# A change to a kernel

A Trainium2 kernel in raw Bass. Each change is traced through the code before it is run; then its result is given, and at the end why.

## The inputs

From the reference program:

~~~python
kernel_name = 'mk_decoder_preln_d2_seqx_r8_722e11'
~~~

The reference program's inputs, by name, type and shape:

~~~text
x: float32 [2, 512, 128]
ctx_1024: float32 [2, 77, 128]
mask_BxSxS2_ik1: int32 [2, 512, 77]
L0_attn_w_qkv: float32 [384, 128]
L0_attn_w_out: float32 [128, 128]
L0_attn_b_out: float32 [128]
L0_attn_norm_g: float32 [1, 16, 1, 1]
L0_attn_norm_b: float32 [1, 16, 1, 1]
L0_xattn_gamma_media: float32 [128]
L0_xattn_beta_media: float32 [128]
L0_xattn_gamma_lat: float32 [128]
L0_xattn_beta_lat: float32 [128]
L0_xattn_Wq: float32 [128, 1024]
L0_xattn_bq: float32 [1024]
L0_xattn_Wkv: float32 [128, 2048]
L0_xattn_bkv: float32 [2048]
L0_xattn_Wo: float32 [1024, 128]
L0_xattn_bo: float32 [128]
L0_ffn_alpha: float32 []
L0_ffn_w_gate: float32 [128, 8]
L0_ffn_b_gate: float32 [8]
L0_ffn_W1m: float32 [128, 512]
L0_ffn_b1m: float32 [512]
L0_ffn_W2m: float32 [512, 128]
L0_ffn_b2m: float32 [128]
L0_ffn_W1e: float32 [8, 128, 512]
L0_ffn_b1e: float32 [8, 512]
L0_ffn_W2e: float32 [8, 512, 128]
L0_ffn_b2e: float32 [8, 128]
L1_attn_Wq: float32 [128, 1024]
L1_attn_bq: float32 [1024]
L1_attn_Wkv: float32 [128, 256]
L1_attn_bkv: float32 [256]
L1_attn_Wo: float32 [1024, 128]
L1_xattn_Wq: float32 [128, 128]
L1_xattn_bq: float32 [128]
L1_xattn_Wk: float32 [128, 128]
L1_xattn_bk: float32 [128]
L1_xattn_Wv: float32 [128, 128]
L1_xattn_bv: float32 [128]
L1_xattn_ln_gamma: float32 [128]
L1_xattn_ln_beta: float32 [128]
L1_ffn_router_w: float32 [8, 128]
L1_ffn_router_b: float32 [8]
L1_ffn_lang_w: float32 [4, 128]
L1_ffn_lang_b: float32 [4]
L1_ffn_w1: float32 [8, 128, 512]
L1_ffn_b1: float32 [8, 512]
L1_ffn_w2: float32 [8, 512, 128]
L1_ffn_b2: float32 [8, 128]
~~~

## The kernel

This version passes the check below. Parts that the changes do not touch are left out, as marked.

~~~python
from contextlib import ExitStack
import numpy as np
import concourse.bass as bass
from concourse import mybir
P = 128
B = 2
S = 512
NT = S // P
C = 77
H = 8
HA = 16
HID = 512
SX = 592
PAD = SX - S - C
# ... lines 15 to 29 left out
AX = mybir.AxisListType.X
# ... lines 31 to 36 left out
COLS, N_COLS = offsets([
    ("norm_b", 1), ("gamma_media", 1), ("beta_media", 1), ("gamma_lat", 1), ("beta_lat", 1),
    ("X_bq", H), ("X_bv", H), ("F_b1m", NM), ("D_bq", H), ("D_bk", 1), ("D_bv", 1),
    ("E_bq", 1), ("E_bk", 1)])
ROWS, N_ROWS = offsets([
# ... lines 42 to 45 left out
CONSTS, N_CONSTS = offsets([
    ("ident", P), ("blocks", 2 * P), ("head_sum", HA), ("causal", P), ("iota", NE), ("ones", 1), ("peT", S)])
LN_ORDER = ["A0", "A1", "X0", "X1", "F0", "F1", "D0", "D1", "E0", "M0", "E1", "M1"]
W_A_BIAS, W_A, W_X_BIAS, W_X, W_F_BIAS, W_F, W_D, W_E_BETA, W_E = range(1, 10)
READ_BY_LN = {"X": W_A, "F": W_X, "D": W_F, "E": W_D, "M": W_E}
# ... lines 51 to 53 left out
def late_chain(b):
    return [[("stats", "E", b)], [("hat", "E", b)], [("turnx", "E", b)], [("E_q", b)], [("E_s", b)], [("E_exp", b)],
            [("E_t", b)], [("E_o", b)], [("E_ln", b)], [("stats", "M", b)], [("hat", "M", b)], [("turnx", "M", b)],
            [("split", "M", b), ("M_router", b)], [("M_lang", b)], [("M_best", b)], [("M_gates", b)], [("M_b2", b)]]
# ... lines 58 to 67 stand in the diff
    ("chunk", 5), ("split", "F", 1), ("F_gate", 1), *chunks(6, 10), ("F_split", 1, 0), ("chunk", 10),
    ("F_split", 1, 1), ("chunk", 11), ("F_out", 0), ("chunk", 12), ("stats", "D", 0), ("chunk", 13), ("hat", "D", 0),
    ("chunk", 14), ("turnx", "D", 0), ("chunk", 15), ("split", "D", 0), ("chunk", 16), ("keys", "D", 0),
    ("chunk", 17), ("values", 0), ("queries", 16), ("chunk", 18), ("chunk", 19), ("queries", 17), ("chunk", 20), ("chunk", 21),
    ("scores", 16, 0), ("chunk", 22), ("scores", 16, 1), ("chunk", 23), ("scores", 16, 2), ("scores", 16, 3)]
late_d = late_chain(0)
D_LATE = {
    16: [[("F_out", 1)], [], []], 17: [[("stats", "D", 1)], [], []], 18: [[("hat", "D", 1)], [], []],
    19: [[("turnx", "D", 1)], [], []], 20: [[("split", "D", 1)], [], []], 21: [[("keys", "D", 1)], [], []],
# ... lines 77 to 80 left out
D_FILL = [[("hidden", 0)], [("hidden", 1)], [("chunk", 0)], [("chunk", 1)]]
# ... lines 82 to 84 left out
for n in M_PAIRS:
    M_ITEMS += [("pair", n), *(late_d[16] if n == 2 else []), *M_LATE.get(n, [])]
def follow(do, items):
    for name, *args in items:
        if name in do:
            do[name](*args)
def build(nc, t):
    ctx = ExitStack()
    with ctx:
        def sb(name, shape, dt=F32):
            return ctx.enter_context(nc.sbuf_tensor(name, shape, dt))
        def sem(name):
            return ctx.enter_context(nc.semaphore(name))
        KB2 = 2048
        base = (nc.sbuf_base + 63) // 64 * 64
        prob_bytes = NT * SX * 4
# ... lines 101 to 103 left out
        XW_AT = EXP_AT + 8 * KB2
        W_AT = XW_AT + 8 * KB2
# ... lines 106 to 109 left out
        cols, rows, consts = sb("cols", [P, N_COLS]), sb("rows", [P, N_ROWS]), sb("consts", [P, N_CONSTS])
        x = [sb(f"x{b}", [P, NT, P]) for b in range(B)]
        ctx_tok, ctxT = sb("ctx_tok", [C, B, P]), sb("ctxT", [P, B, C])
        mask = at("mask", [P, B, NT, C], LATE_AT, I32)
        A_wqkvT, A_woutT = sb("A_wqkvT", [P, 3 * P]), sb("A_woutT", [P, P])
        X_WqT, X_WkT, X_WvT, X_Wo = (at(f"X_W{n}", [P, H, P], XW_AT + i * 2 * KB2)
# ... lines 116 to 128 left out
        def col(name, n=1, at=0):
            return cols[:, COLS[name] + at:COLS[name] + at + n]
# ... lines 131 to 134 left out
        def flat(ap):
            return ap.rearrange("p a b -> p (a b)")
# ... lines 137 to 143 left out
        xT = [sb(f"xT{b}", [P, SX]) for b in range(B)]
# ... lines 145 to 154 left out
        X_A, X_V = (at(n, [P, H, P], W_AT + i * 2 * KB2) for i, n in enumerate(("X_A", "X_V")))
        X_r0, X_bias = sb("X_r0", [P, H]), sb("X_bias", [P, P])
# ... lines 157 to 162 left out
        q_hi, q_lo = ([sb(f"q_{n}{p}", [P, S], F32R) for p in range(2)] for n in ("hi", "lo"))
        q_full = [sb(f"q_full{p}", [P, S]) for p in range(2)]
        probs = [sb(f"probs{p}", [P, NT, SX]) for p in range(2)]
        pT_hi, pT_lo = ([at(f"pT_{n}{k}", [P, S], PT_AT + (2 * k + m) * KB2, F32R) for k in range(NT + 1)]
                        for m, n in enumerate(("hi", "lo")))
        pT = [at(f"pT{k}", [P, S], PT_AT + 2 * k * KB2) for k in range(NT)]
        uT = [sb(f"uT{p}", [P, S]) for p in range(2)]
# ... lines 170 to 177 left out
        h_full = [sb(f"h_full{i}", [P, S]) for i in range(4)]
# ... lines 179 to 184 left out
        e_lim = sb("e_lim", [P, B * NT * C])
        e_tmp = at("e_tmp", [P, B * NT * C], LATE_AT + 2560)
        e_kT, e_v = sb("e_kT", [P, B, C]), sb("e_v", [C, B, P])
        e_qT, e_on, e_og = (at(f"e_{n}", [P, NT, P], LATE_AT + i * KB2) for i, n in enumerate(("qT", "on", "og")))
        e_pT = at("e_pT", [C, S], LATE_AT + 3 * KB2)
        e_s, e_p = (at(f"e_{n}", [P, NT, C], LATE_AT + 4 * KB2 + i * 1280) for i, n in enumerate("sp"))
# ... lines 191 to 200 left out
        m_s, m_g0, m_g1 = (sb(n, [P, B, NT]) for n in ("m_s", "m_g0", "m_g1"))
        m_oh, m_og = sb("m_oh", [P, B, 2, NT, NE]), sb("m_og", [P, B, 2, NT, NE])
        gates = [sb(f"gates{b}", [P, NT, NE]) for b in range(B)]
# ... lines 204 to 210 stand in the diff
                   "E1": 6, "M1": 6}
        GATE_BANK, K_BANK, V_BANK, LATE_BANK = (6, 5), (7, 3), (5, 3), (3, 6)
        ld = {n: sem(f"ld_{n}") for n in (
            "ident", "consts", "cols", "rows", "rows2", "x0", "x1", "ctx", "ctxT", "mask", "A_wqkvT", "A_woutT", "X_Wqk",
            "X_Wvo", "F_W", "D_W", "E_W", "M_W", "M_b1")}
        x_written = [sem(f"x_written{b}") for b in range(B)]
        (ln_bn, ln_stats, ln_eps, ln_rstd, ln_hat, ln_mm, ln_xT, z_hi_s, z_split) = (
            sem(n) for n in ("ln_bn", "ln_stats", "ln_eps", "ln_rstd", "ln_hat", "ln_mm", "ln_xT", "z_hi",
                             "z_split"))
        fills, a_mask_ready, f_alpha = sem("fills"), sem("a_mask_ready"), sem("f_alpha")
        (a_q_mm, a_kv_mm, a_q, a_kv_lo, a_kv_hi, a_g_mm, a_g, a_v_mm, a_vsum, a_gq_mm, a_t1, a_n2_mm, a_n2, a_norm,
         a_rnorm, a_o_mm, a_o, a_oT_mm, a_oT, a_y_mm) = (sem("a_" + n) for n in (
             "q_mm", "kv_mm", "q", "kv_lo", "kv_hi", "g_mm", "g", "v_mm", "vsum", "gq_mm", "t1", "n2_mm", "n2", "norm",
             "rnorm", "o_mm", "o", "oT_mm", "oT", "y_mm"))
        (c_bn_s, c_stats, c_eps, c_rstd_s, c_hat_s, c_mm, c_zT, c_tok_s, c_tok_ready) = (sem("c_" + n) for n in (
# ... lines 226 to 232 stand in the diff
        w_hi_s, w_ready, r_mm, q_first, q_hi_s, q_ready = (sem(n) for n in (
            "w_hi", "w_ready", "r_mm", "q_first", "q_hi", "q_ready"))
        s_mm, max_ready, exp_done, denom_ready, rdenom_ready, probs_ready = (sem(n) for n in (
            "s_mm", "max_ready", "exp_done", "denom_ready", "rdenom_ready", "probs_ready"))
        t_mm, pT_hi_s, pT_lo_s, pT_act, pT_dve, v_mm, u_ready, o_mm = (sem(n) for n in (
            "t_mm", "pT_hi", "pT_lo", "pT_act", "pT_dve", "v_mm", "u_ready", "o_mm"))
        h_mm, h_gelu, y_mm = (sem(n) for n in ("h_mm", "h_gelu", "y_mm"))
        ws_hi, ws_ready = sem("ws_hi"), sem("ws_ready")
        y_added, b2_added = sem("y_added"), sem("b2_added")
        (f_mean, f_lg_mm, f_pick, f_idx_s, f_nmax_s, f_exp, f_w2,
         f_bias_s) = (sem("f_" + n) for n in (
             "mean", "lg_mm", "pick", "idx", "nmax", "exp", "w2",
             "bias"))
        f_ld = [[sem(f"f_ld{b}{k}") for k in range(2)] for b in range(B)]
        (e_lim_s, e_kv_mm, e_k_s, e_v_s, e_q_mm, e_q, e_s_mm, e_max, e_exp, e_t_mm, e_pT_s,
         e_o_mm, e_norm, e_st, e_eps, e_r) = (sem("e_" + n) for n in (
             "lim", "kv_mm", "k", "v", "q_mm", "q", "s_mm", "max", "exp", "t_mm", "pT",
             "o_mm", "norm", "st", "eps", "r"))
        (m_lg_mm, m_chain, m_lexp, m_exp, m_gates, m_gT_mm, m_gT, m_b_mm) = (
            sem("m_" + n) for n in ("lg_mm", "chain", "lexp", "exp", "gates", "gT_mm", "gT", "b_mm"))
        m_raw = [sem(f"m_raw{i}") for i in range(2)]
        m_w2_ld = sem("m_w2_ld")
        stored = sem("stored")
        def ln_index(stage, b):
            return LN_ORDER.index(f"{stage}{b}")
        def z_index(stage, b):
            return len([n for n in LN_ORDER[:ln_index(stage, b)] if n[0] not in "AE"])
        def v_index(kind, b):
            return (0 if kind == "X" else B) + b
        HEADS = B * H
        class Head:
            def __init__(self, g):
                self.g, self.kind = g, "X" if g < HEADS else "D"
                self.b, self.h, self.p = g // H % B, g % H, g % 2
                self.chunks = NT + 1 if self.kind == "X" else NT
                self.c0 = self.chunks * g if self.kind == "X" else HEADS * (NT + 1) + NT * (g - HEADS)
            def chunk(self, k):
                return k if self.kind == "X" else NT - 1 - k
            def keys(self, i):
                return SX if self.kind == "X" else (i + 1) * P
            def sum_groups(self):
                return [(0, 1), (1, 2), (2, 3), (3, 4)] if self.kind == "X" else [(0, 1), (1, 2), (2, 4)]
# ... lines 275 to 283 left out
        def _(sp):
            def load(dst, src, s):
                sp.dma_start(dst, src).then_inc(s, 16)
# ... lines 287 to 336 left out
        def _(pool):
# ... lines 338 to 348 left out
            def add_row(b, r, stage):
                pool.wait_ge(ln_hat, ln_index(stage, b) + 1)
                g.tensor_tensor(x[b][:], x[b][:], r.unsqueeze(1).to_broadcast((P, NT, P)),
                                ALU.add).then_inc(x_written[b], 1)
            def context_tokens():
# ... lines 354 to 365 left out
                g.tensor_tensor(flat(c_lo[:]), flat(c_tok[:]), flat(c_hi[:]), ALU.subtract).then_inc(c_tok_ready, 1)
            def split_w(gh):
                hd = Head(gh)
                if gh >= 2:
                    pool.wait_ge(r_mm, gh - 1)
                g.tensor_tensor(w_hi[hd.p][:], hd.weights(), const("ones", 1).to_broadcast((P, P)),
                                ALU.mult).then_inc(w_hi_s, 1)
                pool.wait_ge(w_hi_s, gh + 1)
                g.tensor_tensor(w_lo[hd.p][:], hd.weights(), w_hi[hd.p][:], ALU.subtract).then_inc(w_ready, 1)
            def split_q(gh):
                p = gh % 2
                pool.wait_ge(q_hi_s, gh + 1)
                g.tensor_tensor(q_lo[p][:], q_full[p][:], q_hi[p][:], ALU.subtract).then_inc(q_ready, 1)
# ... lines 379 to 412 left out
            def f_gate(b):
                pool.wait_ge(ln_xT, ln_index("F", b) + 1)
                g.tensor_scalar(mean_bc[:, b, :], xsum[:, b:b + 1].to_broadcast((P, P)), 1.0 / S, 1.0,
# ... lines 416 to 427 left out
            def x_bias():
                pool.wait_ge(w_bias, 1)
                for b in range(B):
                    add_row(b, X_bias[:], "X")
                g.tensor_copy(ident_bf[:], ident).then_inc(bf_ready, 1)
                g.tensor_copy(causal_bf[:], const("causal", P)).then_inc(bf_ready, 1)
            do = {"stats": norm, "F_main": f_main, "F_gate": f_gate, "F_split": f_split, "X_bias": x_bias,
                  "E_o": e_o_piece, "E_s": e_beta}
            norm("A", 0)
            norm("A", 1)
            pool.wait_ge(ld["rows"], 16)
            for b in range(B):
# ... lines 440 to 452 stand in the diff
            split_w(2)
            for j in range(NT):
                normalise(0, j)
            for gh in range(HEADS):
                if gh + 3 < HEADS + 2:
                    if gh + 3 >= HEADS:
                        pool.wait_ge(ld["D_W"], 3 * 16)
                    split_w(gh + 3)
                follow(do, X_LATE.get(gh, []))
# ... lines 462 to 464 left out
            def f_queries(gh):
                split_q(gh)
                if gh == HEADS:
                    split_w(HEADS + 2)
            do["queries"] = f_queries
            do["scores"] = normalise
            follow(do, F_ITEMS)
            for gh in range(HEADS, 2 * HEADS):
                more = gh + 1 < 2 * HEADS
                start, middle, end = D_LATE.get(gh, [[], [], []])
                if gh + 3 < 2 * HEADS:
                    split_w(gh + 3)
# ... lines 477 to 491 left out
        def _(act):
            a = nc.scalar
            def turnx(stage, b):
                act.wait_ge(ln_mm, ln_index(stage, b) + 1)
                src = bank[TR_BANK[f"{stage}{b}"]]
# ... lines 497 to 504 stand in the diff
                    a.copy(dst, src).then_inc(ln_xT, 1)
            def tokens(b):
                act.wait_ge(tok_mm, b + 1)
                a.copy(flat(tok_hi[b][:]), bank[X_U]).then_inc(tok_hi_s, 1)
            def f_gate(b):
# ... lines 510 to 512 left out
            def gelu(g, src, func, bias):
# ... lines 514 to 516 left out
                a.activation(h_full[g % 4][:], src, func, bias=bias).then_inc(h_gelu, 1)
            def f_gelu(n):
                if n >= F_CHUNKS:
                    return
                b, k = F_UNITS[n // NM]
                m = n % NM
                if k is None:
                    bias = col("F_b1m", 1, m)
                else:
                    if m == 0:
                        act.wait_ge(f_ld[b][k], 4 * 16)
                    bias = F_b1e[b][k][:, m:m + 1]
                gelu(n, bank[F_H[n % 2]], ACT.Gelu_apprx_tanh, bias)
            def m_gelu(n):
                gelu(F_CHUNKS + n, bank[M_H[n % 2]], ACT.Gelu, M_b1[:, n % (NE * NM):n % (NE * NM) + 1])
            def e_q_piece(b):
                act.wait_ge(e_q_mm, b + 1)
                a.activation(flat(e_qT[:]), bank[LATE_BANK[b]], ACT.Identity, bias=col("E_bq")).then_inc(e_q, 1)
# ... lines 535 to 540 left out
            def e_t_piece(b):
                act.wait_ge(e_t_mm, b + 1)
                a.copy(e_pT[:], bank[LATE_BANK[b]][0:C, :]).then_inc(e_pT_s, 1)
# ... lines 544 to 549 left out
            def m_gates_piece(b):
                act.wait_ge(m_gT_mm, b + 1)
                a.copy(gT[b][:], bank[LATE_BANK[b]][0:NE, :]).then_inc(m_gT, 1)
# ... lines 553 to 565 stand in the diff
            def a_root(b):
                act.wait_ge(a_n2, b + 1)
                a.activation(norm1[:, b], norm2[:, b], ACT.Sqrt).then_inc(a_norm, 1)
            def a_turned(b):
                act.wait_ge(a_oT_mm, b + 1)
                act.wait_ge(a_vsum, b + 1)
                a.activation(t1[b][:], bank[4 * b], ACT.Identity, bias=vsum[:, b:b + 1]).then_inc(a_oT, 1)
            turnx("A", 0)
            a_keys(0)
            turnx("A", 1)
            a_root(0)
            for i in range(2):
# ... lines 578 to 592 stand in the diff
                hd = Head(gh)
                act.wait_ge(r_mm, gh + 1)
                if gh >= 2:
# ... lines 596 to 602 stand in the diff
                act.wait_ge(max_ready, gh * NT + j + 1)
                if gh >= 2:
                    act.wait_ge(t_mm, Head(gh - 1).c0)
                if hd.kind == "X":
                    src = psum[:, X_S[j % 2][0]:X_S[j % 2][1] + 1, 0:SX // 2]
                    dst = probs[hd.p][:, i, :].rearrange("p (a n) -> p a n", a=2)
                else:
                    src, dst = bank[D_S[j % 2]][:, 0:hd.keys(i)], probs[hd.p][:, i, 0:hd.keys(i)]
                a.activation(dst, src, ACT.Exp, bias=neg_max[:, hd.p, i:i + 1],
                             accum_out=sums[:, hd.p, i:i + 1]).then_inc(exp_done, 1)
            def x_turned_hi(gh, k):
# ... lines 614 to 617 left out
                n = C if k == NT else P
                a.copy(pT_hi[k][0:n, :], bank[X_T[k % 2]][0:n, :]).then_inc(pT_hi_s, 1)
            def d_query_hi(gh):
                act.wait_ge(q_first, gh - HEADS + 1)
                act.wait_ge(s_mm, (gh - 1) * NT)
                a.copy(q_hi[gh % 2][:], q_full[gh % 2][:]).then_inc(q_hi_s, 1)
            def d_turned(gh, k):
# ... lines 625 to 627 left out
                lo = hd.chunk(k) * P
                a.copy(pT[k][:, lo:S], bank[D_T[k % 2]][:, lo:S]).then_inc(pT_act, 1)
            def weighted(gh):
# ... lines 631 to 634 left out
                a.copy(uT[hd.p][:], bank[X_U if hd.kind == "X" else D_U]).then_inc(u_ready, 1)
            x_query_hi(0)
            a_root(1)
# ... lines 638 to 650 stand in the diff
                    weighted(gh - 1)
                x_turned_hi(gh, 0)
                x_turned_hi(gh, 1)
                follow(do, X_LATE.get(gh, []))
# ... lines 655 to 661 left out
                if gh + 2 < HEADS:
                    x_query_hi(gh + 2)
            weighted(HEADS - 1)
            follow(do, X_FILL[4])
            do["scores"], do["queries"] = exp_scores, d_query_hi
            follow(do, F_ITEMS)
            do["hidden"], do["chunk"] = m_gelu, lambda n: m_gelu(n + 2)
            act.wait_ge(ld["M_b1"], 16)
            for gh in range(HEADS, 2 * HEADS):
                more = gh + 1 < 2 * HEADS
                start, middle, end = D_LATE.get(gh, [[], [], []])
# ... lines 673 to 692 left out
        def _(dve):
# ... lines 694 to 707 left out
            def ln_hat_of(stage, b):
                dve.wait_ge(ln_rstd, ln_index(stage, b) + 1)
# ... lines 710 to 713 left out
            def split_z(stage, b):
                n = z_index(stage, b)
                dve.wait_ge(ln_xT, ln_index(stage, b) + 1)
                v.tensor_copy(z_hi[b][:], xT[b][:, 0:S]).then_inc(z_hi_s, 1)
                dve.wait_ge(z_hi_s, n + 1)
                v.tensor_tensor(z_lo[b][:], xT[b][:, 0:S], z_hi[b][:], ALU.subtract).then_inc(z_split, 1)
            def keys(kind, b):
                n = v_index(kind, b)
                full, size = xT[b][:], SX
                if kind == "D":
                    full, size = flat(xhat[b][:]), S
                    dve.wait_ge(d_k_mm, b + 1)
                    v.scalar_tensor_tensor(full, bank[K_BANK[b]], col("D_bk"), const("peT", S), ALU.add,
                                           ALU.add).then_inc(d_k_full, 1)
                    dve.wait_ge(d_k_full, b + 1)
                    v.tensor_scalar(k_hi[b][:, 0:size], full, SCALE, None, ALU.mult).then_inc(k_hi_s, 1)
                dve.wait_ge(k_hi_s, n + 1)
                v.scalar_tensor_tensor(k_lo[b][:, 0:size], full, SCALE, k_hi[b][:, 0:size], ALU.mult,
                                       ALU.subtract).then_inc(keys_ready, 1)
            def values_of(b):
                dve.wait_ge(d_v_mm, b + 1)
                v.tensor_tensor(values[b][:], tiled(bank[V_BANK[b]]),
                                row("D_bv").unsqueeze(1).to_broadcast((P, NT, P)), ALU.add).then_inc(d_v_ready, 1)
            def tokens(b):
                dve.wait_ge(tok_hi_s, b + 1)
                v.tensor_tensor(flat(tok_lo[b][:]), bank[X_U], flat(tok_hi[b][:]), ALU.subtract).then_inc(tok_ready, 1)
            def f_gate(b):
# ... lines 741 to 769 left out
            def e_s_piece(b):
                dve.wait_ge(e_s_mm, b + 1)
                v.tensor_tensor(flat(e_s[:]), bank[LATE_BANK[b]][:, 0:NT * C],
                                e_lim[:, b * NT * C:(b + 1) * NT * C], ALU.min).then_inc(e_norm, 1)
# ... lines 774 to 805 left out
            def m_router(b):
# ... lines 807 to 809 left out
                then(v.tensor_tensor(m_lg[b][:],
                                     bank[LATE_BANK[b]][:, 0:NT * (NE + NL)].rearrange("p (n e) -> p n e", n=NT),
                                     row("M_bias", NE + NL).unsqueeze(1).to_broadcast((P, NT, NE + NL)), ALU.add))
                then(v.tensor_reduce(m_lmax[:, b], lang, AX, ALU.max))
                then(v.tensor_tensor(m_ld[:, b], lang, m_lmax[:, b].unsqueeze(2).to_broadcast(tiles), ALU.subtract))
            def m_lang(b):
# ... lines 816 to 819 left out
                then(v.tensor_tensor(m_lp[:, b, :, 0:NL], m_le[:, b], m_lr[:, b].unsqueeze(2).to_broadcast(tiles),
# ... lines 821 to 833 left out
            def m_best(b):
# ... lines 835 to 839 left out
                for k, gk in enumerate((m_g0, m_g1)):
                    then(v.tensor_tensor(m_oh[:, b, k], const("iota", NE).unsqueeze(1).to_broadcast((P, NT, NE)),
                                         m_idxf[:, b, :, k:k + 1].to_broadcast((P, NT, NE)), ALU.is_equal))
                    then(v.tensor_tensor(m_og[:, b, k], m_oh[:, b, k],
                                         gk[:, b].unsqueeze(2).to_broadcast((P, NT, NE)), ALU.mult))
                assert done[0] == M_CHAIN * (b + 1)
                v.tensor_tensor(gates[b][:], m_og[:, b, 0], m_og[:, b, 1], ALU.add).then_inc(m_gates, 1)
            def x_add(kind, b):
                bias, _ = W_OF[kind]
                dve.wait_ge(o_mm, (HEADS if kind == "D" else 0) + H * (b + 1))
                dve.wait_ge(x_written[b], bias)
                v.tensor_tensor(x[b][:], tiled(bank[X_W if kind == "X" else D_W_BANK]), x[b][:],
                                ALU.add).then_inc(x_written[b], 1)
            def m_b2(b):
                dve.wait_ge(m_b_mm, b + 1)
                v.tensor_tensor(x[b][:], tiled(bank[LATE_BANK[b]]), x[b][:], ALU.add).then_inc(b2_added, 1)
# ... lines 856 to 862 stand in the diff
                dve.wait_ge(r_mm, gh + 1)
                dve.wait_ge(q_ready, gh - 1)
                v.scalar_tensor_tensor(q_full[hd.p][:], bank[D_R], col("D_bq", 1, hd.h), const("peT", S), ALU.add,
                                       ALU.add).then_inc(q_first, 1)
            def max_scores(gh, j):
                hd, i = Head(gh), ORDER[j]
                dve.wait_ge(s_mm, gh * NT + j + 1)
                if hd.kind == "X":
                    scores, axes = psum[:, X_S[j % 2][0]:X_S[j % 2][1] + 1, 0:SX // 2], mybir.AxisListType.XY
                else:
                    scores, axes = bank[D_S[j % 2]][:, 0:hd.keys(i)], AX
                v.tensor_reduce(neg_max[:, hd.p, i:i + 1], scores, axes, ALU.max, negate=True).then_inc(max_ready, 1)
            def reciprocals(gh, part):
# ... lines 876 to 878 left out
                dve.wait_ge(exp_done, gh * NT + end)
                total = sums[:, hd.p, i:i + n]
                if hd.kind == "X":
                    pad = probs[hd.p][:, i:i + n, S + C:S + C + 1].rearrange("p n a -> p (n a)")
                    v.scalar_tensor_tensor(denom[:, hd.p, i:i + n], pad, -float(PAD), total, ALU.mult,
# ... lines 884 to 887 left out
            def x_turned_lo(gh, k):
                hd = Head(gh)
                dve.wait_ge(pT_hi_s, hd.c0 + k + 1)
                n = C if k == NT else P
                v.tensor_tensor(pT_lo[k][0:n, :], bank[X_T[k % 2]][0:n, :], pT_hi[k][0:n, :],
                                ALU.subtract).then_inc(pT_lo_s, 1)
            def d_turned(gh, k):
# ... lines 895 to 897 left out
                lo = hd.chunk(k) * P
                v.tensor_copy(pT[k][:, lo:S], bank[D_T[k % 2]][:, lo:S]).then_inc(pT_dve, 1)
            do = {"stats": ln_stats_of, "hat": ln_hat_of, "split": split_z, "keys": keys, "tokens": tokens, "x_add": x_add,
# ... lines 901 to 907 stand in the diff
                v.tensor_tensor(gm[b][:], bank[4 * b][:, 0:2 * P], a_mask[:], ALU.mult).then_inc(a_g, 1)
                dve.wait_ge(a_v_mm, b + 1)
                v.tensor_tensor(vsum[:, b:b + 1], bank[4 * b + 2][:, 0:1], col("norm_b"),
# ... lines 911 to 919 left out
            def a_divide(b):
# ... lines 921 to 925 left out
                v.tensor_tensor(kv[b][:, 0:S].rearrange(heads, e=P // HA),
                                bank[4 * b + 3].rearrange(heads, e=P // HA),
                                rnorm[:, b].unsqueeze(2).to_broadcast((P, NT * HA, P // HA)),
                                ALU.mult).then_inc(a_o, 1)
# ... lines 930 to 933 left out
            def e_kv():
                dve.wait_ge(e_kv_mm, 1)
                v.tensor_scalar(flat(e_kT[:]), bank[X_U][:, 0:B * C], col("E_bk"), SCALE, ALU.add,
                                ALU.mult).then_inc(e_k_s, 1)
                v.tensor_tensor(e_v[:], bank[X_U][0:C, 2 * P:4 * P].rearrange("c (b d) -> c b d", b=B),
                                rows[0:C, ROWS["E_bv"]:ROWS["E_bv"] + P].unsqueeze(1).to_broadcast((C, B, P)),
                                ALU.add).then_inc(e_v_s, 1)
            def x_bias():
                dve.wait_ge(w_b_mm, 1)
                v.tensor_tensor(X_bias[:], bank[X_U][:, 0:P], row("X_bo"), ALU.add).then_inc(w_bias, 1)
            do["E_kv"], do["X_bias"] = e_kv, x_bias
# ... lines 945 to 954 left out
            dve.wait_ge(ld["cols"], 16)
# ... lines 956 to 973 left out
            ln_stats_of("X", 0)
            a_kv_copy(1)
            ln_hat_of("X", 0)
# ... lines 977 to 984 stand in the diff
                dve.wait_ge(ld["mask"], 16)
                v.tensor_scalar(e_tmp[:], mask[:].rearrange("p b n c -> p (b n c)"), 0.0, -2.0, ALU.is_equal,
                                ALU.mult).then_inc(e_lim_s, 1)
# ... lines 988 to 991 left out
                v.tensor_scalar(f_1a[:], f_a[:], -1.0, 1.0, ALU.mult, ALU.add).then_inc(f_alpha, 1)
                dve.wait_ge(ld["F_W"], 3 * 16)
                v.tensor_scalar(F_W2m[:], F_W2m[:], f_a[:], None, ALU.mult).then_inc(f_w2, 1)
# ... lines 995 to 1020 stand in the diff
                    max_scores(gh + 1, 2)
                    reciprocals(gh + 1, 1)
                x_turned_lo(gh, 3)
                if more:
                    max_scores(gh + 1, 3)
# ... lines 1026 to 1029 left out
                if gh + 2 < HEADS:
                    x_query_lo(gh + 2)
            def d_scores(gh, j):
                max_scores(gh, j)
# ... lines 1034 to 1036 left out
                elif j == NT - 1:
                    reciprocals(gh, 2)
            do["queries"] = d_query
            do["scores"] = d_scores
            follow(do, F_ITEMS)
            for gh in range(HEADS, 2 * HEADS):
                more = gh + 1 < 2 * HEADS
                start, middle, end = D_LATE.get(gh, [[], [], []])
                d_turned(gh, 1)
                if more:
                    max_scores(gh + 1, 0)
                follow(do, start)
                if more:
                    reciprocals(gh + 1, 0)
                    max_scores(gh + 1, 1)
# ... lines 1052 to 1054 left out
                if more:
                    reciprocals(gh + 1, 1)
                    max_scores(gh + 1, 2)
                follow(do, middle)
                if more:
                    max_scores(gh + 1, 3)
# ... lines 1061 to 1079 left out
        def _(pe):
            def mm(out, lhsT, rhs, start=True, stop=True):
                return nc.tensor.matmul(out, lhsT, rhs, start=start, stop=stop, skip_group_check=True)
# ... lines 1083 to 1086 left out
            def tile_of(bk, i, n=P):
                return bank[bk][:, i * n:(i + 1) * n]
            def turnx(stage, b):
                pe.wait_ge(ln_hat, ln_index(stage, b) + 1)
# ... lines 1091 to 1093 left out
            def keys(kind, b):
                if kind == "D":
                    pe.wait_ge(ln_xT, ln_index("D", b) + 1)
                    mm(bank[K_BANK[b]], D_Wkv[:, 0:P], xT[b][:, 0:S]).then_inc(d_k_mm, 1)
# ... lines 1098 to 1102 left out
            def tokens(b):
                pe.wait_ge(ln_xT, ln_index("X", b) + 1)
# ... lines 1105 to 1107 left out
            def f_gate(b):
                pe.wait_ge(f_mean, b + 1)
                mm(bank[GATE_BANK[b]][:, 0:NE], mean_bc[:, b, :], F_w_gate[:]).then_inc(f_lg_mm, 1)
            def hidden(g, bk, slot, b, m):
# ... lines 1112 to 1120 left out
            def f_hidden(n):
                u = n // NM
                b, k = F_UNITS[u]
                if n % NM == 0:
                    if k is None:
                        pe.wait_ge(z_split, z_index("F", b) + 1)
                    pe.wait_ge(ws_ready, {None: 1}.get(k, 2 + 2 * b + (k or 0)))
# ... lines 1128 to 1136 left out
            def e_q_piece(b):
                pe.wait_ge(ln_xT, ln_index("E", b) + 1)
                mm(bank[LATE_BANK[b]], E_Wq[:], xT[b][:, 0:S]).then_inc(e_q_mm, 1)
            def e_s_piece(b):
                pe.wait_ge(e_q, b + 1)
                for i in range(NT):
                    last = mm(bank[LATE_BANK[b]][:, i * C:(i + 1) * C], e_qT[:, i, :], e_kT[:, b, :])
                last.then_inc(e_s_mm, 1)
            def e_t_piece(b):
                pe.wait_ge(e_exp, b + 1)
                for i in range(NT):
                    last = nc.tensor.transpose(bank[LATE_BANK[b]][0:C, i * P:(i + 1) * P], e_p[:, i, :], ident)
                last.then_inc(e_t_mm, 1)
            def e_o_piece(b):
                pe.wait_ge(e_pT_s, b + 1)
                for i in range(NT):
                    last = mm(tile_of(LATE_BANK[b], i), e_pT[:, i * P:(i + 1) * P], e_v[:, b, :])
                last.then_inc(e_o_mm, 1)
            def m_router(b):
                pe.wait_ge(ln_xT, ln_index("M", b) + 1)
                for i in range(NT):
                    last = mm(tile_of(LATE_BANK[b], i, NE + NL), xT[b][:, i * P:(i + 1) * P], M_w[:])
# ... lines 1159 to 1164 left out
            def m_b2(b):
                pe.wait_ge(m_gT, b + 1)
                for i in range(NT):
                    last = mm(tile_of(LATE_BANK[b], i), gT[b][:, i * P:(i + 1) * P], M_b2[:])
                last.then_inc(m_b_mm, 1)
            def e_kv():
                pe.wait_ge(ld["ctxT"], 16)
                pe.wait_ge(ld["E_W"], 3 * 16)
                mm(bank[X_U][:, 0:B * C], E_Wk[:], flat(ctxT[:]))
# ... lines 1174 to 1185 stand in the diff
                hd = Head(gh)
                pe.wait_ge(w_ready, gh + 1)
                if hd.h == 0:
                    pe.wait_ge(z_hi_s, z_index(hd.kind, hd.b) + 1)
                mm(bank[bk], w_hi[hd.p][:], z_hi[hd.b][:], True, False)
                mm(bank[bk], w_lo[hd.p][:], z_hi[hd.b][:], False, False)
                if hd.h == 0:
# ... lines 1193 to 1201 stand in the diff
                else:
                    pe.wait_ge(x_written[0], W_F)
                queries(gh, D_R)
            def scores(gh, j):
# ... lines 1206 to 1209 left out
                if n >= 2:
                    pe.wait_ge(exp_done, n - 1)
                pe.wait_ge(q_ready, gh + 1)
                w, b = slice(i * P, (i + 1) * P), hd.b
                if hd.kind == "X":
                    for half in range(2):
                        r = slice(half * SX // 2, (half + 1) * SX // 2)
                        last = mm3(bank[X_S[j % 2][half]][:, 0:SX // 2], q_hi[hd.p][:, w], q_lo[hd.p][:, w],
                                   k_hi[b][:, r], k_lo[b][:, r])
                else:
                    if n == NT * HEADS + 1:
                        pe.wait_ge(d_v_ready, 1)
                    dst, n = bank[D_S[j % 2]], hd.keys(i)
                    mm3(dst[:, 0:n], q_hi[hd.p][:, w], q_lo[hd.p][:, w], k_hi[b][:, 0:n], k_lo[b][:, 0:n], True, False)
                    last = mm(dst[:, n - P:n], ident_bf[:], causal_bf[:], False, True)
                last.then_inc(s_mm, 1)
            def x_turn_tile(gh, k, i):
                n = C if k == NT else P
                return nc.tensor.transpose(bank[X_T[k % 2]][0:n, i * P:(i + 1) * P],
# ... lines 1229 to 1244 left out
            def x_weigh(gh, k):
                hd = Head(gh)
                n, l_hi, l_lo = P, tok_hi[hd.b][:, k % NT, :], tok_lo[hd.b][:, k % NT, :]
                if k == NT:
                    n, l_hi, l_lo = C, c_hi[:, hd.b, :], c_lo[:, hd.b, :]
# ... lines 1250 to 1256 left out
                mm(bank[X_U], l_hi, pT_hi[k][0:n, :], k == 0, False)
                mm(bank[X_U], l_lo, pT_hi[k][0:n, :], False, False)
                pe.wait_ge(pT_lo_s, hd.c0 + k + 1)
                mm(bank[X_U], l_hi, pT_lo[k][0:n, :], False, k == NT).then_inc(v_mm, 1)
            def d_turn(gh, k):
                hd = Head(gh)
                c = hd.chunk(k)
# ... lines 1264 to 1271 left out
            def d_weigh(gh, k):
                hd = Head(gh)
                c = hd.chunk(k)
# ... lines 1275 to 1278 left out
                mm(bank[D_U][:, c * P:S], values[hd.b][:, c, :], pT[k][:, c * P:S], k == 0,
                   k == NT - 1).then_inc(v_mm, 1)
            def project(gh):
                hd = Head(gh)
                bk, w = (X_W, X_V) if hd.kind == "X" else (D_W_BANK, D_Wo)
                pe.wait_ge(u_ready, gh + 1)
                if hd.h == 0 and hd.b:
                    pe.wait_ge(x_written[0], W_OF[hd.kind][1])
                for i in range(NT):
# ... lines 1288 to 1296 stand in the diff
                mm(bank[4 * b + 1], A_wqkvT[:, 0:P], xT[b][:, 0:S]).then_inc(a_q_mm, 1)
            def a_gram(b):
                pe.wait_ge(a_kv_lo, b + 1)
                pe.wait_ge(a_kv_hi, b + 1)
                k4 = kv[b][:].rearrange("p (n w) -> p n w", n=NT)
                for i in range(NT):
                    last = mm(bank[4 * b][:, 0:2 * P], k4[:, i, 0:P], k4[:, i, :], i == 0, i == NT - 1)
                last.then_inc(a_g_mm, 1)
            def a_vsums(b):
                k4 = kv[b][:].rearrange("p (n w) -> p n w", n=NT)
                for i in range(NT):
                    last = mm(bank[4 * b + 2][:, 0:1], k4[:, i, P:2 * P], const("ones", 1), i == 0, i == NT - 1)
                last.then_inc(a_v_mm, 1)
            def a_squares(b):
                pe.wait_ge(a_g, b + 1)
                pe.wait_ge(a_q, b + 1)
                mm(bank[4 * b + 1], gm[b][:, 0:P], qT[b][:]).then_inc(a_gq_mm, 1)
            def a_outputs(b):
                for i in range(NT):
                    last = mm(tile_of(4 * b + 3, i), qT[b][:, i * P:(i + 1) * P], gm[b][:, P:2 * P])
                last.then_inc(a_o_mm, 1)
            def a_norms(b):
                pe.wait_ge(a_t1, b + 1)
                for i in range(NT):
                    last = mm(tile_of(4 * b + 2, i, HA), t1[b][:, i * P:(i + 1) * P], const("head_sum", HA))
                last.then_inc(a_n2_mm, 1)
            def a_turn(b):
                pe.wait_ge(a_o, b + 1)
                pe.wait_ge(a_vsum, b + 1)
                for i in range(NT):
                    last = nc.tensor.transpose(tile_of(4 * b, i), kv[b][:, i * P:(i + 1) * P], ident)
                last.then_inc(a_oT_mm, 1)
            def a_project(b):
                pe.wait_ge(a_oT, b + 1)
                for i in range(NT):
                    last = mm(tile_of(4 * b + 1, i), t1[b][:, i * P:(i + 1) * P], A_woutT[:])
                last.then_inc(a_y_mm, 1)
            pe.wait_ge(ld["ident"], 16)
# ... lines 1335 to 1341 stand in the diff
            a_gram(0)
            a_vsums(0)
            a_squares(0)
            a_outputs(0)
            a_norms(0)
            pe.wait_ge(ld["X_Wqk"], 2 * 16)
            for h in range(H):
                last = mm(tile_of((5, 7)[h // 4], h % 4), X_WqT[:, h, :], X_WkT[:, h, :])
# ... lines 1350 to 1370 stand in the diff
            a_vsums(1)
            a_squares(1)
            pe.wait_ge(a_n2, 1)
            x_queries(0)
            a_outputs(1)
# ... lines 1376 to 1404 stand in the diff
                    pe.wait_ge(e_v_s, 1)
                elif gh == 7:
                    pe.wait_ge(w_bias, 1)
                elif gh == 11:
                    pe.wait_ge(ln_xT, ln_index("F", 0) + 1)
                elif gh == 12:
# ... lines 1411 to 1420 left out
                if gh + 2 < HEADS:
                    x_queries(gh + 2)
# ... lines 1423 to 1428 left out
            pe.wait_ge(bf_ready, 2)
            do["queries"], do["scores"] = d_queries, scores
            follow(do, F_ITEMS)
            def m_hidden(n):
# ... lines 1433 to 1437 left out
                if n == 1:
                    pe.wait_ge(exp_done, 2 * HEADS * NT)
                hidden(F_CHUNKS + n, M_H[n % 2], u % NE, u // NE, n % NM)
# ... lines 1441 to 1503 left out
def kernel(**inputs):
# ... lines 1505 to 1511 left out
    cols = {
# ... lines 1513 to 1549 left out
~~~

## The check

Each version is built for the chip and then run in the instruction-level simulator with its race detector on. The run must end, and the outputs must be finite and agree with the reference within bounds. A version can fail by a data race, a semaphore race, a deadlock, NaN or inf, wrong values, a read of memory that it has not written, or a refusal by the build. The simulator fills memory that was never written with NaN and refuses most reads of bytes that still belong to an earlier tile. The race detector takes semaphore waits and drains, with what follows from them, as order. Queue order serves between TensorE's matmuls and transposes, except in the row-tile case below; on another engine it does not order a compute instruction's write after an earlier compute instruction's read, whatever the distance. It also counts as data races, when nothing orders them, two engines on one PSUM bank and 32-partition quadrant, reads included; two matmuls from different row tiles of one tiling mode into one bank and quadrant; and two Pool instructions in which different Q7 cores both read or both write the same 16 partitions, the cores being counted from each operand's start partition. A wait on an engine's compute instruction covers its earlier compute instructions. Most reads of SBUF or PSUM bytes last written under another tensor's name are refused, padding included.

## Change 1, to the kernel above

~~~diff
--- before.py
+++ after.py
@@ -58,10 +58,11 @@
 def chunks(first, end):
     return [("chunk", n) for n in range(first, end)]
 X_LATE = {
-    0: [("stats", "X", 1)], 1: [("hat", "X", 1)], 2: [("turnx", "X", 1)], 3: [("split", "X", 1), ("tokens", 1)],
+    0: [("X_values", 1), ("stats", "X", 1)], 1: [("hat", "X", 1)], 2: [("turnx", "X", 1)], 3: [("split", "X", 1), ("tokens", 1)],
     4: [("keys", "X", 1)], 5: [("limits",)], 6: [("E_kv",)], 7: [("X_bias",)], 13: [("F_main",)],
     8: [("x_add", "X", 0)], 9: [("stats", "F", 0)], 10: [("hat", "F", 0)], 11: [("turnx", "F", 0)],
     12: [("split", "F", 0), ("F_gate", 0)], 14: [("F_split", 0, 0)], 15: [("F_split", 0, 1)]}
+U_READERS = {"tokens", "E_kv", "X_bias", "F_gate"}
 X_FILL = [[("hidden", 0)], [("hidden", 1)], [("chunk", 0)], [("chunk", 1)], [("chunk", 2)]]
 F_ITEMS = [
     ("x_add", "X", 1), ("stats", "F", 1), ("chunk", 3), ("hat", "F", 1), ("chunk", 4), ("turnx", "F", 1),
@@ -204,7 +205,7 @@
         gT = B * [sb("gT", [NE, S])]
         psum = ctx.enter_context(nc.psum_tensor("psum", [P, 8, S], F32))
         bank = [psum[:, i, :] for i in range(8)]
-        X_S, X_T, X_U, X_W, X_Q = ((0, 1), (2, 3)), (4, 5), 6, 7, (2, 0)
+        X_S, X_T, X_U, X_W, X_Q = ((0, 1), (2, 3)), (4, 5), 6, 7, (2, 7, 0)
         D_S, D_T, D_R, D_U, D_W_BANK = (4, 5), (6, 7), 2, 0, 1
         F_H, F_Y, M_H, M_Y = (0, 1), (2, 3), (2, 5), (4, 3)
         TR_BANK = {"A0": 0, "A1": 4, "X0": 1, "X1": 6, "F0": 6, "F1": 4, "D0": 6, "D1": 3, "E0": 3, "M0": 3,
@@ -226,7 +227,7 @@
             "bn", "stats", "eps", "rstd", "hat", "mm", "zT", "tok", "tok_ready"))
         w_a_mm, w_a, w_v_mm, w_v, w_r_mm, w_r, w_b_mm, w_bias = (
             sem("w_" + n) for n in ("a_mm", "a", "v_mm", "v", "r_mm", "r", "b_mm", "bias"))
-        bf_ready = sem("bf_ready")
+        bf_ready, pad_ready = sem("bf_ready"), sem("pad_ready")
         tok_mm, tok_hi_s, tok_ready = sem("tok_mm"), sem("tok_hi"), sem("tok_ready")
         k_hi_s, keys_ready, d_k_mm, d_k_full, d_v_mm, d_v_ready = (sem(n) for n in (
             "k_hi", "keys_ready", "d_k_mm", "d_k_full", "d_v_mm", "d_v_ready"))
@@ -440,13 +441,13 @@
                 add_row(b, row("A_b_out"), "A")
             pool.wait_ge(ld["ident"], 16)
             pool.wait_ge(ld["consts"], 16)
-            pool.wait_ge(w_a, 1)
-            split_w(0)
-            split_w(1)
             pool.wait_ge(c_stats, 1)
             g.tensor_scalar(c_var[:], c_mv[:, :, 1], LN_EPS, 1.0, ALU.add, ALU.mult).then_inc(c_eps, 1)
             pool.wait_ge(c_eps, 1)
             g.tensor_tensor(c_rstd[:], c_var[:], minus_half[0:C, 0:B], ALU.pow).then_inc(c_rstd_s, 1)
+            pool.wait_ge(w_a, 1)
+            split_w(0)
+            split_w(1)
             norm("X", 0)
             pool.wait_ge(q_ready, 1)
             context_tokens()
@@ -497,8 +498,9 @@
                 dst = xT[b][:, 0:S]
                 if stage == "X":
                     lat = dict(scale=col("gamma_lat"), bias=col("beta_lat"))
-                    a.activation(xT[b][:, S + C:SX], src[:, 0:1].to_broadcast((P, PAD)), ACT.Identity, **lat)
                     a.activation(dst, src, ACT.Identity, **lat).then_inc(ln_xT, 1)
+                    a.activation(xT[b][:, S + C:SX], src[:, 0:1].to_broadcast((P, PAD)), ACT.Identity,
+                                 **lat).then_inc(pad_ready, 1)
                 elif stage == "F":
                     a.activation(dst, src, ACT.Copy, accum_out=xsum[:, b:b + 1]).then_inc(ln_xT, 1)
                 else:
@@ -553,13 +555,17 @@
             def x_keys(kind, b):
                 if kind == "X":
                     act.wait_ge(ln_xT, ln_index("X", b) + 1)
+                    act.wait_ge(pad_ready, b + 1)
                     act.wait_ge(c_zT, 1)
                     a.mul(k_hi[b][:], xT[b][:], SCALE).then_inc(k_hi_s, 1)
-            do = {"turnx": turnx, "tokens": tokens, "keys": x_keys, "F_gate": f_gate, "hidden": f_gelu, "chunk": lambda n: f_gelu(n + 2),
+            def x_values(i):
+                act.wait_ge(w_v_mm, i + 1)
+                a.copy(flat(X_V[:, 4 * i:4 * i + 4, :]), bank[X_W]).then_inc(w_v, 1)
+            do = {"turnx": turnx, "tokens": tokens, "keys": x_keys, "X_values": x_values, "F_gate": f_gate, "hidden": f_gelu, "chunk": lambda n: f_gelu(n + 2),
                   "E_q": e_q_piece, "E_exp": e_exp_piece, "E_t": e_t_piece,
                   "M_lang": m_lang, "M_best": m_best, "M_gates": m_gates_piece}
             def a_keys(b):
-                act.wait_ge(a_kv_mm, b + 1)
+                act.wait_ge(a_kv_mm, 2 * b + 1)
                 a.copy(kv[b][:, 0:S], bank[4 * b + 2]).then_inc(a_kv_lo, 1)
                 act.wait_ge(a_q_mm, b + 1)
                 a.copy(qT[b][:], bank[4 * b + 1]).then_inc(a_q, 1)
@@ -578,15 +584,15 @@
                 act.wait_ge(w_a_mm, i + 1)
                 a.copy(flat(X_A[:, 4 * i:4 * i + 4, :]), bank[5 + 2 * i]).then_inc(w_a, 1)
             a_turned(0)
-            act.wait_ge(w_r_mm, 1)
-            a.copy(X_r0[:], bank[6][:, 0:H]).then_inc(w_r, 1)
-            a_keys(1)
             act.wait_ge(ld["cols"], 16)
             act.wait_ge(c_mm, 1)
             for b in range(B):
                 last = a.activation(xT[b][:, S:S + C], bank[4][:, b * C:(b + 1) * C], ACT.Identity,
                                     scale=col("gamma_media"), bias=col("beta_media"))
             last.then_inc(c_zT, 1)
+            a_keys(1)
+            act.wait_ge(w_r_mm, 1)
+            a.copy(X_r0[:], bank[0][:, 0:H]).then_inc(w_r, 1)
             turnx("X", 0)
             x_keys("X", 0)
             def x_query_hi(gh):
@@ -596,7 +602,7 @@
                     act.wait_ge(s_mm, (gh - 1) * NT)
                 else:
                     act.wait_ge(w_r, 1)
-                a.activation(q_hi[hd.p][:], bank[X_Q[min(gh, 1)]], ACT.Identity,
+                a.activation(q_hi[hd.p][:], bank[X_Q[min(gh, 2)]], ACT.Identity,
                              bias=X_r0[:, hd.h:hd.h + 1]).then_inc(q_hi_s, 1)
             def exp_scores(gh, j):
                 hd, i = Head(gh), ORDER[j]
@@ -638,13 +644,11 @@
             exp_scores(0, 0)
             exp_scores(0, 1)
             a_turned(1)
+            x_query_hi(1)
             exp_scores(0, 2)
             exp_scores(0, 3)
             tokens(0)
-            for i in range(2):
-                act.wait_ge(w_v_mm, i + 1)
-                a.copy(flat(X_V[:, 4 * i:4 * i + 4, :]), bank[(7, 4)[i]]).then_inc(w_v, 1)
-            x_query_hi(1)
+            x_values(0)
             for gh in range(HEADS):
                 more = gh + 1 < HEADS
                 if gh:
@@ -856,7 +860,7 @@
             def x_query_lo(gh):
                 hd = Head(gh)
                 dve.wait_ge(q_hi_s, gh + 1)
-                v.scalar_tensor_tensor(q_lo[hd.p][:], bank[X_Q[min(gh, 1)]], X_r0[:, hd.h:hd.h + 1], q_hi[hd.p][:],
+                v.scalar_tensor_tensor(q_lo[hd.p][:], bank[X_Q[min(gh, 2)]], X_r0[:, hd.h:hd.h + 1], q_hi[hd.p][:],
                                        ALU.add, ALU.subtract).then_inc(q_ready, 1)
             def d_query(gh):
                 hd = Head(gh)
@@ -901,7 +905,7 @@
                   "values": values_of, "F_gate": f_gate, "F_split": f_split, "F_out": f_out, "E_s": e_s_piece,
                   "E_o": e_o_piece, "E_ln": e_ln_piece, "M_router": m_router, "M_lang": m_lang, "M_best": m_best, "M_b2": m_b2}
             def a_kv_copy(b):
-                dve.wait_ge(a_kv_mm, b + 1)
+                dve.wait_ge(a_kv_mm, 2 * b + 2)
                 v.tensor_copy(kv[b][:, S:2 * S], bank[4 * b + 3]).then_inc(a_kv_hi, 1)
             def a_gram(b):
                 dve.wait_ge(a_g_mm, b + 1)
@@ -977,8 +981,8 @@
             dve.wait_ge(fills, 2)
             a_gram(1)
             split_z("X", 0)
+            keys("X", 0)
             a_products(1)
-            keys("X", 0)
             x_query_lo(0)
             a_norms(1)
             def limits_and_alpha():
@@ -995,26 +999,28 @@
                 v.tensor_scalar(f_bias0[:], row("F_b2m"), f_a[:], None, ALU.mult).then_inc(f_alpha, 1)
                 dve.wait_ge(f_alpha, 3)
             max_scores(0, 0)
+            max_scores(0, 1)
             a_divide(1)
-            max_scores(0, 1)
             reciprocals(0, 0)
             max_scores(0, 2)
+            x_query_lo(1)
             reciprocals(0, 1)
             max_scores(0, 3)
             reciprocals(0, 2)
             a_add(1)
             reciprocals(0, 3)
             tokens(0)
-            x_query_lo(1)
             do["limits"] = limits_and_alpha
             for gh in range(HEADS):
                 more = gh + 1 < HEADS
                 x_turned_lo(gh, 0)
                 x_turned_lo(gh, 1)
-                follow(do, X_LATE.get(gh, []))
+                late = X_LATE.get(gh, [])
+                follow(do, [item for item in late if item[0] in U_READERS])
                 if more:
                     max_scores(gh + 1, 0)
                     max_scores(gh + 1, 1)
+                follow(do, [item for item in late if item[0] not in U_READERS])
                 x_turned_lo(gh, 2)
                 if more:
                     reciprocals(gh + 1, 0)
@@ -1174,12 +1180,18 @@
                 for b in range(B):
                     last = mm(bank[X_U][0:C, (2 + b) * P:(3 + b) * P], ctxT[:, b, :], E_Wv[:])
                 last.then_inc(e_kv_mm, 1)
+            def x_values(i):
+                if i:
+                    pe.wait_ge(w_v, 1)
+                for h in range(4 * i, 4 * i + 4):
+                    last = mm(tile_of(X_W, h % 4), X_WvT[:, h, :], X_Wo[:, h, :])
+                last.then_inc(w_v_mm, 1)
             def x_bias():
                 for h in range(H):
                     last = mm(bank[X_U][:, 0:P], col("X_bv", 1, h).to_broadcast((P, P)), X_Wo[:, h, :], h == 0, h == H - 1)
                 last.then_inc(w_b_mm, 1)
             do = {"turnx": turnx, "keys": keys, "tokens": tokens, "F_gate": f_gate, "hidden": f_hidden, "chunk": f_chunk,
-                  "E_kv": e_kv, "X_bias": x_bias,
+                  "E_kv": e_kv, "X_bias": x_bias, "X_values": x_values,
                   "E_q": e_q_piece, "E_s": e_s_piece, "E_t": e_t_piece, "E_o": e_o_piece,
                   "values": values_of, "M_router": m_router, "M_gates": m_gates_piece, "M_b2": m_b2}
             def queries(gh, bk):
@@ -1193,9 +1205,11 @@
                     pe.wait_ge(z_split, z_index(hd.kind, hd.b) + 1)
                 mm(bank[bk], w_hi[hd.p][:], z_lo[hd.b][:], False, True).then_inc(r_mm, 1)
             def x_queries(gh):
-                if gh:
-                    pe.wait_ge(exp_done, max(gh - 1, 0) * NT + 3)
-                queries(gh, X_Q[min(gh, 1)])
+                if gh == 1:
+                    pe.wait_ge(a_o, B)
+                elif gh:
+                    pe.wait_ge(exp_done, (gh - 1) * NT + 3)
+                queries(gh, X_Q[min(gh, 2)])
             def d_queries(gh):
                 if gh > HEADS:
                     pe.wait_ge(q_first, gh - HEADS)
@@ -1288,9 +1302,9 @@
                     last = mm(tile_of(bk, i), uT[hd.p][:, i * P:(i + 1) * P], w[:, hd.h, :], hd.h == 0 and i == 0,
                               hd.h == H - 1)
                 last.then_inc(o_mm, 1)
-            def a_keys(b):
-                for i in range(NT):
-                    last = mm(bank[4 * b + 2 + i // 2][:, (i % 2) * 2 * P:(i % 2 + 1) * 2 * P],
+            def a_keys(b, half):
+                for i in range(2 * half, 2 * half + 2):
+                    last = mm(bank[4 * b + 2 + half][:, (i % 2) * 2 * P:(i % 2 + 1) * 2 * P],
                               xT[b][:, i * P:(i + 1) * P], A_wqkvT[:, P:3 * P])
                 last.then_inc(a_kv_mm, 1)
             def a_queries(b):
@@ -1335,7 +1349,8 @@
             turnx("A", 0)
             pe.wait_ge(ld["A_wqkvT"], 16)
             pe.wait_ge(ln_xT, 1)
-            a_keys(0)
+            a_keys(0, 0)
+            a_keys(0, 1)
             a_queries(0)
             turnx("A", 1)
             pe.wait_ge(ld["consts"], 16)
@@ -1350,21 +1365,21 @@
                 if h % 4 == 3:
                     last.then_inc(w_a_mm, 1)
             a_turn(0)
-            pe.wait_ge(ld["cols"], 16)
-            for h in range(H):
-                last = mm(bank[6][:, h:h + 1], X_WkT[:, h, :], col("X_bq", 1, h))
-            last.then_inc(w_r_mm, 1)
-            pe.wait_ge(ld["A_woutT"], 16)
-            a_project(0)
             pe.wait_ge(ln_xT, 2)
-            pe.wait_ge(w_a, 2)
-            pe.wait_ge(w_r, 1)
-            a_keys(1)
-            a_queries(1)
             pe.wait_ge(c_hat_s, 1)
             for b in range(B):
                 last = nc.tensor.transpose(bank[4][:, b * C:(b + 1) * C], c_hat[:, b, :], ident[0:C, 0:C])
             last.then_inc(c_mm, 1)
+            a_keys(1, 0)
+            pe.wait_ge(ld["A_woutT"], 16)
+            a_project(0)
+            pe.wait_ge(w_a, 2)
+            a_keys(1, 1)
+            a_queries(1)
+            pe.wait_ge(ld["cols"], 16)
+            for h in range(H):
+                last = mm(bank[0][:, h:h + 1], X_WkT[:, h, :], col("X_bq", 1, h))
+            last.then_inc(w_r_mm, 1)
             pe.wait_ge(c_zT, 1)
             a_gram(1)
             turnx("X", 0)
@@ -1376,29 +1391,29 @@
             a_norms(1)
             scores(0, 0)
             scores(0, 1)
-            a_turn(1)
             pe.wait_ge(a_n2, 2)
             tokens(0)
             scores(0, 2)
+            a_turn(1)
+            x_queries(1)
             scores(0, 3)
             a_project(1)
             pe.wait_ge(ld["X_Wvo"], 2 * 16)
-            for h in range(H):
-                last = mm(tile_of((7, 4)[h // 4], h % 4), X_WvT[:, h, :], X_Wo[:, h, :])
-                if h % 4 == 3:
-                    last.then_inc(w_v_mm, 1)
-            x_queries(1)
-            pe.wait_ge(w_v, 2)
+            pe.wait_ge(q_ready, 2)
+            x_values(0)
+            pe.wait_ge(a_oT, 2)
             pe.wait_ge(x_written[1], W_A)
             for gh in range(HEADS):
                 more = gh + 1 < HEADS
                 x_turn_first(gh)
                 scores(gh + 1, 0) if more else follow(do, X_FILL[0])
                 if gh:
+                    if gh == 1:
+                        pe.wait_ge(w_v, 2)
                     project(gh - 1)
                 follow(do, X_LATE.get(gh, []))
                 if gh == 2:
-                    pe.wait_ge(ln_xT, ln_index("X", 1) + 1)
+                    pe.wait_ge(pad_ready, 2)
                 elif gh == 3:
                     pe.wait_ge(tok_ready, 2)
                 elif gh == 6:
~~~

### Trace

1. The hunks, in order.
- X_LATE[0] gains ("X_values", 1). U_READERS is new.
- X_Q becomes (2, 7, 0). The semaphore pad_ready is new.
- Pool: the c_var/c_rstd pair moves ahead of split_w(0) and split_w(1).
- ACT turnx "X": ln_xT is now on the main activation; the pad activation follows and increments pad_ready. x_keys waits on both.
- ACT: x_values copies both X_V halves from bank 7. a_keys waits 2b+1. c_zT and a_keys(1) precede the X_r0 copy, now from bank 0. x_query_hi(1) moves into head 0.
- DVE: a_kv_copy waits 2b+2; keys("X",0), max_scores(0,1) and x_query_lo(1) move earlier; late items are split around two max_scores.
- PE: x_values and half-wise a_keys; x_queries(1) waits a_o; X_r0 matmuls, media transposes and a_project(0) are reordered; waits w_v 2, pad_ready 2 and a_oT 2 are placed anew.

2. a_kv_mm counts. PE calls a_keys(0,0), (0,1), (1,0), (1,1), giving 1, 2, 3, 4. ACT for b=0 waits 1 and reads bank 2; for b=1 it waits 3 and reads bank 6. DVE waits 2 for bank 3 and 4 for bank 7. Each bank is complete at its count, and while ACT reads the first half's bank PE writes another bank.

3. Does a_keys(1,0) find bank 6 free? The old X_r0 product was there and has left. a_keys(1,1) into bank 7 and a_queries(1) into bank 5 follow `pe.wait_ge(w_a, 2)`, which covers the ACT copies of banks 5 and 7. xT[1] is covered by ln_xT 2.

4. Media transposes go to bank 4 directly after ln_xT 2, so ACT's read of TR_BANK A1 = 4 has ended. The next writer of bank 4, a_gram(1), still follows `pe.wait_ge(c_zT, 1)`.

5. X_r0 in bank 0: a_turn(0) wrote it and ACT a_turned(0) read it. PE passes a_oT 1 inside a_project(0), which precedes the new matmuls. The next writer is scores(0,0); it waits q_ready 1, which DVE raises after q_hi_s 1, and ACT raises that after w_r 1. X_r0 has finished leaving bank 0 by then.

6. Can the moved c_hat_s wait lock up? PE now blocks on c_hat_s before a_project(0). If the producer of c_hat sat behind a_add(0), which needs a_y_mm 1, there would be a cycle. The lines holding c_hat and the early DVE order are left out, so this stays open. Pool's part does move earlier: c_rstd no longer sits behind w_a. ACT waits c_mm before a_keys(1), while PE issues c_mm before a_keys(1,0), so those two agree.

7. Pad move. Bank 1 (X0) is read a second time after ln_xT. Its next PE writer is scores(0,0), behind q_ready 1, and x_query_hi(0) comes after the pad and x_keys on ACT. For X1 in bank 6, PE waits `pad_ready, 2` at gh 2 before weighing into bank 6. k_hi reads the whole of xT after pad_ready b+1, and DVE keys reads xT after k_hi_s. split_z reads 0:S only, which ln_xT covers.

8. Query 1 in bank 7. Its earlier reader is a_divide(1); `pe.wait_ge(a_o, B)` covers it. The DVE order is max(0,0), max(0,1), a_divide(1), so scores(0,1) must not need a_o: PE issues it before a_turn(1), and n=1 skips the exp_done wait. scores(0,2) needs exp_done 1, which needs max_ready 1 only.
Then PE runs a_turn(1) and x_queries(1); ACT runs a_turned(1), x_query_hi(1), exp(0,2); DVE runs max(0,2), x_query_lo(1), reciprocals, max(0,3). q_hi_s 2 needs r_mm 2, which needs w_ready 2 from Pool's early split_w(1). scores(0,3) needs exp_done 2, already issued ahead of a_turned(1). No cycle appears.

9. Bank 7 next takes x_values(0), after `pe.wait_ge(q_ready, 2)`, so both readers of query 1 are done. ACT copies it (w_v 1), then PE at gh 0 runs x_values(1) behind `pe.wait_ge(w_v, 1)`. ACT copies that in follow at gh 0. project(0) runs at gh 1 after w_v 2, covering both the free bank and all of X_V. Each tile starts its own single matmul, so cleared bits lose nothing. X_WvT is read later than before; what reuses its bytes is in left-out DMA lines.

10. x_queries(2) goes to bank 0 and waits exp_done 1*4+3 = 7, so scores(1,2), in banks 0 and 1, has been read. scores(2,0) waits q_ready 3. Query 15 waits 59, by the same form.

11. Removed w_v 2 before the loop: it also ordered bank 4 before X_T writes. Bank 4 is now last read by a_turned(1), covered by a_oT 2; bank 5 by x_written[1] W_A. DVE's tokens(0) reading bank 6 now comes after x_query_lo(1), so q_ready 2 no longer implies tok_ready 1. Head 0's first x_weigh matmuls need tok_lo and a free bank 6; the waits before them are in left-out lines, so nothing can be charged here.

12. Reordered late items. gh 3: DVE tokens(1) stays early, and PE waits tok_ready 2; split_z moves behind max_scores(4,1), first needed for queries of head 8. gh 6 and 7: E_kv and X_bias stay early for e_v_s and w_bias. gh 8: x_add follows max_scores(9,1), which PE issues in gh 8; PE needs W_X at project(8), in gh 9. gh 12: F_gate is early; its chain needs f_lg_mm from Pool's mean, not split_z. gh 15 has no next head, so the two groups run in turn. hat X1 at gh 1 precedes PE turnx at gh 2. Keys for batch 1 at gh 4 are ready well before head 8.

13. DVE keys("X",0) before a_products(1) needs k_hi_s 1, from turnx("X",0), which PE issues after a_gram(1). DVE ran a_gram(1) before. PE x_queries(0) needs z_split 1 and a_n2 1, neither from a_products(1). This closes.

14. No printed line yields a fault. The riskiest new access is x_values(0) overwriting query 1 in bank 7, closed by `pe.wait_ge(q_ready, 2)`. What remains open is the unseen place of c_hat and the unseen token wait of head 0. The forecast is a pass.

Verdict before the run: it passes the check (chance of passing: 77 in 100).

### Result

The version passed the check.

## Why change 1 passed

A near version failed with a data race:

~~~text
PsumBankConflict: PSUM bank conflict (core 0): PE WRITE(psum) and the earlier Activation READ(psum) both use PSUM bank 6, partitions 0-31, and nothing orders them: the earlier instruction is Activation instruction #53 and engine PE is only synchronized with Activation instructions through #52.
Prior Instruction I-978 : ACT Activation out=[dt.float32@xT1_set+589:[[592, 128], [1, 3]]] in=[dt.float32@psum_set+3072:[[4096, 128], [0, 3]], dt.float32@cols_set+4:[[37, 128], [1, 1]], dt.float32@cols_set+3:[[37, 128], [1, 1]], 0] func=ActivationFunctionType.Identity  update:S[pad_ready]++1
[cut]
~~~

From that version to this one:

~~~diff
--- before.py
+++ after.py
@@ -1414,5 +1414,5 @@
                 follow(do, X_LATE.get(gh, []))
                 if gh == 2:
-                    pe.wait_ge(ln_xT, ln_index("X", 1) + 1)
+                    pe.wait_ge(pad_ready, 2)
                 elif gh == 3:
                     pe.wait_ge(tok_ready, 2)
~~~

The change moves the pad activation in `turnx` behind the main activation, which raises `ln_xT` as before, so `ln_xT` no longer covers the pad activation, which reads the same PSUM bank again through `src[:, 0:1]`. For X1 that bank is 6 (`"X1": 6`), and bank 6 is also `X_U`.

The near version kept `pe.wait_ge(ln_xT, ln_index("X", 1) + 1)` at `gh == 2`. Its message names the pair's earlier side: Activation #53, writing xT1 at offset 589 = 512 + 77, three columns, reading psum offset 3072 = 6 × 512, updating `pad_ready`. PE was ordered only through #52, and PE's write to bank 6 on partitions 0-31 was refused. The cut message does not print which PE instruction wrote; likely it is the first `x_weigh` matmul into `bank[X_U]` after that wait.

`pe.wait_ge(pad_ready, 2)` waits on the later instruction, and a wait on an engine's compute instruction covers its earlier compute instructions, so both reads are ordered. Before the change the pad activation came first and `ln_xT` covered it. The rule comes from the task's checker and the message. The Trainium skill's PSUM page agrees: a TensorE write against a ScalarE read in one bank and quadrant raises a collision on the chip. The near version on a chip: not run.

The trace in hindsight. The forecast was right. Step 7 decided it: the second read of bank 6 and `pad_ready, 2`.

Step 11 is right that q_ready 2 no longer implies tok_ready 1: DVE used to run `tokens(0)` before `x_query_lo(1)` and now runs it after. Step 1 is inexact in "ln_xT is now on the main activation": the unchanged line shows it there already, and what moved is the pad activation.

Step 6 rested on left-out c_hat lines, step 9 on left-out DMA lines for X_WvT, step 11 on left-out waits in `x_weigh`. The pass settles all three for the simulator: no cycle, no stale bytes, no race.

To carry over. When a PSUM read moves behind the instruction that raises the semaphore, find every later access to that bank by another engine, reads included, and check that it is ordered after the later read, for instance by a wait on that read's semaphore, or on one raised behind a later compute instruction or an explicit drain of the reading engine, as `q_ready` is behind a later compute instruction for bank 1 in step 7.
